# A change to a kernel

A Trainium2 kernel in raw Bass. Each change is traced through the code before it is run; then its result is given, and at the end why.

## The inputs

From the reference program:

~~~python
kernel_name = 'mk_decoder_preln_d2_seqx_r8_617a9c'
~~~

The reference program's inputs, by name, type and shape:

~~~text
x: float32 [8, 256, 128]
ctx_1024: float32 [8, 256, 128]
mask_SxS2_ik0: int32 [256, 256]
L0_attn_A_real: float32 [128]
L0_attn_A_imag: float32 [128]
L0_attn_B: float32 [128, 128]
L0_attn_C: float32 [128, 128]
L0_xattn_Wq: float32 [128, 128]
L0_xattn_bq: float32 [128]
L0_xattn_Wk: float32 [128, 128]
L0_xattn_bk: float32 [128]
L0_xattn_Wv: float32 [128, 128]
L0_xattn_bv: float32 [128]
L0_xattn_Wo: float32 [128, 128]
L0_xattn_bo: float32 [128]
L0_ffn_Wg: float32 [128, 128]
L0_ffn_bg: float32 [128]
L0_ffn_We: float32 [8, 128, 128]
L0_ffn_be: float32 [8, 128]
L1_attn_bv_q: float32 [128]
L1_attn_bv_k: float32 [128]
L1_attn_bv_v: float32 [128]
L1_xattn_Wq: float32 [128, 128]
L1_xattn_bq: float32 [128]
L1_xattn_Wk: float32 [128, 128]
L1_xattn_bk: float32 [128]
L1_xattn_Wv: float32 [128, 128]
L1_xattn_bv: float32 [128]
L1_xattn_Wo: float32 [128, 128]
L1_xattn_bo: float32 [128]
L1_ffn_Wg: float32 [8, 128]
L1_ffn_W1: float32 [8, 256, 128]
L1_ffn_W2: float32 [8, 128, 256]
L1_ffn_W3: float32 [8, 256, 128]
~~~

## The kernel

This version passes the check below. Parts that the changes do not touch are left out, as marked.

~~~python
from contextlib import ExitStack
import concourse.bass as bass
from concourse import mybir
ALU = mybir.AluOpType
ACT = mybir.ActivationFunctionType
AX = mybir.AxisListType
F32 = mybir.dt.float32
BF16 = mybir.dt.bfloat16
I32 = mybir.dt.int32
P = 128
B, S, D = 8, 256, 128
NT = B * S // P
H, HD = 16, 8
E = 8
# ... lines 15 to 60 left out
def decoder(nc, a, out):
    ctx = ExitStack()
    with ctx:
        def sb(name, shape, dt=F32):
            return ctx.enter_context(nc.sbuf_tensor(name, shape, dt))
        def sem(name):
            return ctx.enter_context(nc.semaphore(name))
# ... lines 68 to 71 left out
        score_ps = [bank(f"score_ps{i}") for i in range(2)]
        st_ps = [bank(f"st_ps{i}") for i in range(2)]
        pv_ps = bank("pv_ps")
        work_ps = [bank(f"work_ps{i}") for i in range(3)]
        lane_ps, o_ps, t_ps = work_ps[0:2], pv_ps, work_ps[2]
        quad_ps = [o_ps, t_ps]
        banks = score_ps + st_ps
        def turn_bank(i):
            return (lane_ps + score_ps)[i % 4]
        ident = sb("ident", [P, P])
# ... lines 82 to 106 left out
        wg_pad = sb("wg_pad", [P, 248])
# ... lines 108 to 116 left out
        x_all = sb("x_all", [P, NT, D])
        z6 = sb("z6", [P, NT, D])
# ... lines 119 to 131 left out
        ctx_in = ring("ctx_in", 2, [P, 2, D])
# ... lines 133 to 146 left out
        probs_all = sb("probs_all", [P, 24, S])
        probs = [probs_all[:, 2 * i:2 * i + 2, :] for i in range(12)]
        oT_all = sb("oT_all", [P, 8, S])
        onum, orec = sb("onum", [P, 2, H, 9]), sb("orec", [P, 2, H])
        att, attT = ring("att", 2, [P, 2, D]), ring("attT", 2, [P, S])
        lexp = ring("lexp", 2, [P, 2, D])
# ... lines 153 to 160 left out
        ytmp = ring("ytmp", 2, [P, 2, D])
        zv = ring("zv", 2, [P, 2, D])
# ... lines 163 to 167 left out
        stmp = probs_all[:, 2, :]
        wg_nat = probs_all[0:E, 3, 0:P]
        row_parts = probs_all[0:1, 9:12, :].rearrange("p a n -> p (a n)").bitcast(BF16)[:, 0:9 * P].rearrange(
            "p (s a n) -> p s a n", s=3, a=3)
        row_rest = probs_all[0:1, 13:15, :].rearrange("p a n -> p (a n)")[:, 0:3 * P].rearrange("p (a n) -> p a n", a=3)
        svrow, svs = probs_all[0:1, 4, 0:P], probs_all[0:1, 4, P:S]
        qk_perm = probs_all[0:1, 7:9, :].rearrange("p a (b n) -> p (a b) n", b=2)
        qk_rows = probs_all[0:1, 5:7, :].rearrange("p a (b n) -> p (a b) n", b=2)
        stk_f = stk_all[:, :, :].rearrange("p a n -> p (a n)").bitcast(F32)
        w1T, w3T, w2T = (stk_f[:, 2 * E * P * i:2 * E * P * (i + 1)].rearrange("p (a n) -> p a n", n=P) for i in range(3))
        zT6 = oT_all[:, :, :].rearrange("p a (b n) -> p (a b) n", n=P)
        xgT = z_all[:, :, :].rearrange("p a (b n) -> p (a b) n", n=P)
        xg = probs_all[:, 16:24, :].rearrange("p a (b n) -> p (a b) n", n=P)
# ... lines 181 to 189 left out
        probs_b = probs_all[:, :, :].rearrange("p a n -> p (a n)").bitcast(BF16)
# ... lines 191 to 195 left out
        idpair = sb("idpair", [16, 32 * E])
        idrows = sb("idrows", [16, E, 16], I32)
        ids = sb("ids", [P, 2 * E], I32)
        wslot = sb("wslot", [P, 2 * E])
# ... lines 200 to 207 stand in the diff
        kscr = [dram(f"kscr{i}", (SPLITS, P, S), BF16) for i in range(3)]
        qscr = [dram(f"qscr{i}", (SPLITS, P, S), BF16) for i in range(3)]
# ... lines 210 to 216 stand in the diff
        act_setup, setup_ps, setup_act = sem("act_setup"), sem("setup_ps"), sem("setup_act")
        small_ps, small_read = sem("small_ps"), sem("small_read")
        mask_ready, maskT_psum, mbias_ready = sem("mask_ready"), sem("maskT_psum"), sem("mbias_ready")
        dve_chain = sem("dve_chain")
# ... lines 221 to 250 left out
        rows_out = sem("rows_out")
        zT6_psum, zT6_ready = sem("zT6_psum"), sem("zT6_ready")
        pick_ready, pick_psum = sem("pick_ready"), sem("pick_psum")
        nm_ready, gate_exp = sem("nm_ready"), sem("gate_exp")
        cnt_ready, tot_psum = sem("cnt_ready"), sem("tot_psum")
        moe_turned, moe_wT = sem("moe_turned"), sem("moe_wT")
        hot_low_ready = sem("hot_low_ready")
        hot_tiles, id_psum, idrows_ready = sem("hot_tiles"), sem("id_psum"), sem("idrows_ready")
        ids_stored, ids_ready = sem("ids_stored"), sem("ids_ready")
        ws_added = sem("ws_added")
        gathered = [sem(f"gathered{i}") for i in range(E)]
# ... lines 262 to 269 stand in the diff
                eng.wait_ge(s, v)
        def head_at(h):
            return 64 * (h // 8), h % 8
        def quad_head(q, j):
# ... lines 274 to 287 left out
                ([nat[:, i, :] for i in range(0, 4)], wT[:, 0:4, :]),
                ([nat[:, i, :] for i in range(4, 8)], wT[:, 4:8, :])]
        turn_moe = []
        for src, dst in ((w1n, w1T), (w3n, w3T)):
# ... lines 292 to 298 stand in the diff
            return a[n].rearrange("(o n) -> o n", o=1)
        def col_of(n):
            return a[n].rearrange("(n o) -> n o", o=1)
        N_SMALL = 13
        @block.sync
        def _(sp):
# ... lines 305 to 326 left out
            def store_parts(src_parts, scr, plan, stored):
                slot = 0
                for run in plan:
                    n = len(run)
                    src = src_parts[:, run[0]:run[0] + 1, :].to_broadcast([P, n, S]) if run[0] == run[-1] else \
# ... lines 332 to 358 left out
            def hot_load(b):
                sp.wait_ge(hot_stored, 16 * (b + 1))
                wait(sp, zm_ready, 4 * b)
                sp.dma_start(hotw[:, :, :].rearrange("p e n -> p (e n)"),
                             hotscr[b % 2].rearrange("e n -> (e n)").rearrange("(o n) -> o n", o=1).to_broadcast([P, E * S])
# ... lines 364 to 369 left out
            for step in range(FIRST, END):
# ... lines 371 to 391 left out
                if step == AT["moe_load"]:
                    sp.wait_ge(y_psum[NSSM], B)
                    sp.wait_ge(y_psum[NFF], 2 * B)
# ... lines 395 to 402 stand in the diff
            sp.dma_start(out.rearrange("b (t p) d -> p (b t) d", p=P), x_all[:, :, :]).then_inc(rows_out, 16)
            sp.wait_ge(idrows_ready, 1)
            sp.dma_start(idscr.rearrange("e (h l) -> h e l", l=16), idrows[:, :, :]).then_inc(ids_stored, 16)
# ... lines 406 to 415 stand in the diff
            def step_(ins):
                n[0] += 1
                ins.then_inc(pool_step, 1)
                pool.wait_ge(pool_step, n[0])
            ts, tt = pool.tensor_scalar, pool.tensor_tensor
            step_(pool.memset(ident[:, :], 0.0))
            step_(pool.affine_select(out=ident[:, :], in_=ident[:, :], compare_op=ALU.not_equal, fill=1.0,
# ... lines 423 to 426 left out
            pool.memset(wg_pad[:, :], 0.0).then_inc(pool_const, 1)
            pool.tensor_copy(identb[:, :], ident[:, :])
# ... lines 429 to 454 left out
            def constants_moe():
# ... lines 456 to 466 left out
                step_(pool.tensor_copy(below[:, :].rearrange("p (c e) -> p c e", e=E),
                                       emask[:, :].unsqueeze(1).to_broadcast([P, NT, E])))
# ... lines 469 to 474 left out
            def norm(i, b):
                pool.wait_ge(ln_stats[i], b + 1)
                ts(shift[:, i, b, :], mean_of(i, b), -1.0, None, ALU.mult)
                step_(ts(var_eps[:, i, b, :], mv_all[:, i, b, :, 1], 1e-5, None, ALU.add))
# ... lines 479 to 508 left out
            def masked_part(b):
# ... lines 510 to 512 left out
                tt(em[b % 2][:, :, :, :], mvx[b % 2][:, :, :, :],
                   emx[b % 2][:, :, :].unsqueeze(3).to_broadcast([P, 2, H, 9]), ALU.mult).then_inc(em_ready, 1)
            def add_experts(b):
                pool.wait_ge(relu_done, b + 1)
                tt(xs(b), xs(b), ytmp[b % 2][:, :, :], ALU.add).then_inc(x_ready[NFF], 1)
            def sign_norm(b):
                pool.wait_ge(ln_stats[NSG], b + 1)
                step_(ts(var_eps[:, NSG, b, :], mv_all[:, NSG, b, :, 1], 1e-5, None, ALU.add))
# ... lines 521 to 528 left out
                tt(zv[b % 2][:, :, :], z_sg[b % 2][:, :, :], svb[:, :].unsqueeze(1).to_broadcast([P, 2, P]), ALU.mult)
            def sign_weights(b):
                pool.wait_ge(tanh_done, b + 1)
                step_(ts(aw[b % 2][:, :], aw[b % 2][:, :], 1.0, None, ALU.add))
                tt(aw[b % 2][:, :], aw[b % 2][:, :], halfmask[:, :], ALU.mult).then_inc(aw_ready, 1)
            for step in range(FIRST, END):
# ... lines 535 to 555 left out
                    sign_weights(b)
                for b in due(step, AT["moe_norm"], B):
                    norm(NMOE, b)
                if step == AT["constants"]:
# ... lines 560 to 595 stand in the diff
                return act.activation(o, i, ACT.Copy)
            for i, n in enumerate(("L0_xattn_bq", "L1_xattn_bq", "L0_xattn_bk", "L1_xattn_bk")):
                act.dma_start(qk_rows[:, i, :], row_of(n)).then_inc(ld_small, 16)
            act.dma_start(svrow, row_of("L1_attn_bv_v")).then_inc(ld_small, 16)
# ... lines 600 to 604 left out
            def turned(i):
# ... lines 606 to 611 left out
                copy(dst, src).then_inc(setup_act, 1)
# ... lines 613 to 616 left out
            copy(qk_perm.rearrange("p k (d h) -> p k h d", d=HD), qk_rows.rearrange("p k (h d) -> p k h d", d=HD))
            act.activation(svs, svrow, ACT.Sign).then_inc(act_setup, 1)
            turned(2)
            def norm_apply(i, b, o):
                act.wait_ge(ln_rstd[i], b + 1)
                for t in range(2):
                    ins = act.activation(o[:, t, :], xs(b)[:, t, :], ACT.Identity, bias=shift[:, i, b, t:t + 1],
                                         scale=inv_root[:, i, b, t:t + 1])
                ins.then_inc(z_ready[i], 1)
            def z_turned(i, b, o, ps):
                act.wait_ge(zT_psum[i], b + 1)
                copy(o, ps).then_inc(zT_ready[i], 1)
            def context_turned(b):
                act.wait_ge(ctxT_psum, b + 1)
                copy(ctxT[:, b, :], spot("ctx_turn")).then_inc(ctxT_ready, 1)
            def keys(k):
# ... lines 633 to 637 left out
                copy(columns_of(vx[k % 4], 0, HD),
                     spot("kv_mm")[:, S:2 * S].rearrange("p (t h d) -> p t h d", h=H, d=HD)).then_inc(v_ready, 1)
            def masked_values(b):
                act.wait_ge(mv_psum, b + 1)
                wait(act, em_ready, b - 1)
                copy(mvx[b % 2][:, :, :, :], spot("mv_mm")[:, 0:2 * H * 9]).then_inc(mv_ready, 1)
# ... lines 644 to 648 left out
            def maxima_turned(k):
# ... lines 650 to 652 left out
                copy(mT[k % 2][:, :], spot("max_turn")[0:48, :]).then_inc(m_copied, 1)
            def masked_exp(b):
                act.wait_ge(m_neg, b + 1)
                act.activation(emx[b % 2][:, :, :], emx[b % 2][:, :, :], ACT.Exp).then_inc(emx_ready, 1)
            def exps(n):
# ... lines 658 to 660 left out
                act.activation(probs[n % 12][:, :, :], st_ps[n % 2][:, :], ACT.Exp, scale=SCALE).then_inc(exp_done, 1)
            def evacuate(n):
                act.wait_ge(pv_done, 2 * n + 2)
                copy(oT_all[:, n % 8, :], pv_ps[:, 0:S]).then_inc(o_evac, 1)
            def attention_turned(k):
# ... lines 666 to 668 left out
                copy(attT[k % 2][:, :], spot("att_turn")).then_inc(attT_ready, 1)
            def logits(b):
                act.wait_ge(lg_psum, b + 1)
                wait(act, hot_ready, b - 1)
                copy(lexp[b % 2][:, :, :], spot("ff_logit")).then_inc(lg_copied, 1)
            def logit_exps(b):
                act.wait_ge(lg_max, b + 1)
                wait(act, lg_exp, b)
                for t in range(2):
                    ins = act.activation(ejunk[:, t, :], lexp[b % 2][:, t, :], ACT.Exp,
                                         bias=lmax[b % 2][:, 2 + t:3 + t], accum_out=lmax[b % 2][:, 4 + t:5 + t])
                ins.then_inc(lg_exp, 1)
            def hot_turned(b):
# ... lines 682 to 684 left out
                copy(hotT[b % 2][0:E, :], spot("ff_hturn")[0:E, :])
                copy(hotTb[b % 2][:, :], spot("ff_hturn")[0:E, :]).then_inc(hotT_ready, 1)
            def gated_experts(b):
# ... lines 688 to 690 left out
                for t in range(2):
                    ins = act.activation(ytmp[b % 2][:, t, :], spot("ff_expert")[:, P * t:P * t + P], ACT.Relu,
                                         scale=lmax[b % 2][:, 6 + t:7 + t])
                ins.then_inc(relu_done, 1)
            def signs(b):
# ... lines 696 to 698 left out
                act.activation(qb[b % 2][:, :], spot("sg_turn"), ACT.Sign, scale=sgn[:, 2:3]).then_inc(zT_ready[NSG], 1)
            def tanhs(b):
                act.wait_ge(sg_psum, b + 1)
                wait(act, y_psum[NSG], b - 1)
                act.activation(aw[b % 2][:, :], spot("sg_score")[:, 0:384], ACT.Tanh,
                               scale=2.0 / float(D) ** 0.5).then_inc(tanh_done, 1)
# ... lines 705 to 762 left out
            for j in range(4):
                act.wait_ge(zT6_psum, j + 1)
                copy(zT6[:, 4 * j:4 * j + 4, :], banks[j][:, :]).then_inc(zT6_ready, 1)
            act.wait_ge(nm_ready, 1)
            act.activation(ex[:, :], sc[:, :], ACT.Exp, bias=g[:, 2:3]).then_inc(gate_exp, 1)
            for i in range(len(turn_moe)):
                act.wait_ge(moe_turned, i + 1)
# ... lines 770 to 791 stand in the diff
            tr = nc.tensor.transpose
            pe.wait_ge(pool_const, 1)
            for i, ld, n in ((0, ld_ssm, 32), (1, ld_qk, 64), (2, ld_vo, 64)):
                pe.wait_ge(ld, n)
                for k, s in enumerate(turn[i][0]):
                    ins = tr(banks[i][:, P * k:P * k + P], s, ident[:, :])
                ins.then_inc(setup_ps, 1)
            for t in range(2):
                tr(pv_ps[:, P * t:P * t + P], ident[:, :], ident[:, :])
            pe.wait_ge(ld_small, 16 * N_SMALL)
            pe.wait_ge(act_setup, 1)
            tr(work_ps[2][:, S:S + E], wg_nat, ident[0:E, 0:E])
            for i in range(4):
                mm(work_ps[2][:, S + E + i:S + E + i + 1], qk_perm[:, i, :], ones[0:1, 0:1], start=True, stop=True)
            mm(work_ps[2][:, 384:512], ones[0:1, :], svs, start=True, stop=True)
            pe.wait_ge(setup_act, 3)
            for l in range(2):
                ins = mm(work_ps[2][0:1, P * l:P * l + P], cols[:, CV + l:CV + l + 1], wT[:, WO + l, :], start=True, stop=True)
# ... lines 810 to 817 left out
            def z_turn(i, b, z, item):
                pe.wait_ge(z_ready[i], b + 1)
                ps = take(item, zT_ready[i], b + 1)
                for t in range(2):
                    ins = tr(ps[:, P * t:P * t + P], z[:, t, :], ident[:, :])
                ins.then_inc(zT_psum[i], 1)
            def drive(b):
                pe.wait_ge(zT_ready[NSSM], b + 1)
                ps = take("ssm_drive", wa_ready, b + 1)
                mm(ps[:, :], wT[:, SB, :], zT_ssm[b % 2], start=True, stop=True).then_inc(w_psum, 1)
            def read_state(b):
                pe.wait_ge(h_ready, b + 1)
                ps = take("ssm_read", x_ready[NSSM], b + 1)
                for t in range(2):
                    y = ps[:, P * t:P * t + P]
                    for i in range(2):
                        ins = mm(y, ha[b % 2][:, i, P * t:P * t + P], wT[:, SC, :], start=(i == 0), stop=(i == 1))
                ins.then_inc(y_psum[NSSM], 1)
            def context_turn(b):
                pe.wait_ge(ctx_ld[b % 2], 16 * (b // 2 + 1))
                ps = take("ctx_turn", ctxT_ready, b + 1)
                for t in range(2):
                    ins = tr(ps[:, P * t:P * t + P], ctx_in[b % 2][:, t, :], ident[:, :])
                ins.then_inc(ctxT_psum, 1)
            def keys(k):
# ... lines 843 to 845 left out
                mm(ps[:, 0:S], wT[:, WK + l, :], ctxT[:, b, :], start=True, stop=True)
                for t in range(2):
                    ins = mm(ps[:, S + P * t:S + P * t + P], ctxT[:, b, P * t:P * t + P], wT[:, WV + l, :],
                             start=True, stop=True)
                ins.then_inc(kv_psum, 1)
            def masked_values(b):
# ... lines 852 to 854 left out
                for qt in range(2):
                    for kt in range(2):
                        ins = mm(ps[:, 144 * qt:144 * qt + 144].rearrange("p (h d) -> p h d", d=9),
# ... lines 858 to 860 left out
            def queries(k):
# ... lines 862 to 864 left out
                mm(ps[:, :], wT[:, WQ + l, :], zT_q[k % 2], start=True, stop=True).then_inc(q_psum, 1)
            def score_tile(n):
# ... lines 867 to 871 left out
                for i in range(2):
                    r0, t = head_at(2 * pair + i)
                    ins = mm(score_ps[n % 2][:, S * i:S * i + S], qst[k % 3][r0:r0 + MROW, t, P * qt:P * qt + P],
                             kst[k % 3][r0:r0 + MROW, t, :], start=True, stop=True)
                ins.then_inc(s_psum, 1)
            def max_turn(k):
                pe.wait_ge(m_split, k + 1)
                ps = take("max_turn", m_copied, k + 1)
                for t in range(2):
                    ins = mm(ps[0:48, P * t:P * t + P], mparts[k % 2][:, t, :], identb[:, :], start=True, stop=True)
                ins.then_inc(mT_psum, 1)
            def st_bias(n):
                wait(pe, exp_done, n - 1)
                mm(st_ps[n % 2][:, :], identb[:, :], mbias[:, n % 2, :].unsqueeze(1).to_broadcast([P, 2, S]),
                   start=True, stop=False)
            def st_tile(n):
# ... lines 888 to 894 left out
                for i in range(2):
                    r0, t = head_at(quad_head(s // 4, 2 * (s % 4 // 2) + i))
                    ins = mm(st_ps[n % 2][:, S * i:S * i + S], kst[k % 3][r0:r0 + KROWS, t, P * kt:P * kt + P],
                             qst[k % 3][r0:r0 + KROWS, t, :], start=not masked, stop=(not masked or i == 1))
                ins.then_inc(st_psum, 1)
            def values(n):
# ... lines 901 to 907 left out
                for kt in range(2):
                    for j in range(4):
                        h = quad_head(q, j)
                        ins = mm(pv_ps[32 * j:32 * j + 18, 0:S], vx[k % 4][:, kt, 18 * h - 9 * i:18 * h - 9 * i + 18],
# ... lines 912 to 914 left out
            def turn_out(k):
                pe.wait_ge(o_evac, 2 * k + 2)
                ps = take("out_turn", norm_done, k + 1)
                for t in range(2):
                    for o in range(2):
                        c = S * t + P * o
                        ins = tr(ps[:, c:c + P], oT_all[:, 2 * (k % 4) + o, P * t:P * t + P], ident[:, :])
                ins.then_inc(t_psum, 1)
            def turn_attention(k):
                pe.wait_ge(norm_done, k + 1)
                ps = take("att_turn", attT_ready, k + 1)
                for t in range(2):
                    ins = tr(ps[:, P * t:P * t + P], att[k % 2][:, t, :], ident[:, :])
                ins.then_inc(attT_psum, 1)
            def project(ps, lhs, w, brow):
                mm(ps[:, :], ones3[:, :], rows3[:, brow, :].unsqueeze(1).to_broadcast([P, 2, P]), start=True, stop=False)
                for t in range(2):
                    ins = mm(ps[:, P * t:P * t + P], lhs[:, P * t:P * t + P], w, start=False, stop=(t == 1))
# ... lines 933 to 941 left out
            def mask_turn():
                pe.wait_ge(mask_ready, 1)
                ps = take("mask", mbias_ready, 1)
                for kt in range(2):
                    for qt in range(2):
                        ins = tr(ps[:, S * kt + P * qt:S * kt + P * qt + P], mask[:, qt, P * kt:P * kt + P], ident[:, :])
# ... lines 948 to 954 left out
            def hot_turn(b):
                pe.wait_ge(hot_ready, b + 1)
                ps = take("ff_hturn", hotT_ready, b + 1)
                for t in range(2):
                    ins = tr(ps[0:E, P * t:P * t + P], hot[b % 2][:, t, :], ident[:, :])
                ins.then_inc(hotT_psum, 1)
            def experts(b, t):
                ps = take("ff_expert", relu_done, b + 1) if t == 0 else spot("ff_expert")
                y = ps[:, P * t:P * t + P]
                mm(y, hotT[b % 2][:, P * t:P * t + P], b_exp[:, :], start=True, stop=False)
                for e in range(E):
                    ins = mm(y, zm[:, e, P * t:P * t + P], w_exp[:, e, :], start=False, stop=(e == E - 1))
                ins.then_inc(y_psum[NFF], 1)
            def sign_scores(b):
                pe.wait_ge(zT_ready[NSG], b + 1)
                ps = take("sg_score", tanh_done, b + 1)
                mm(ps[:, 0:S], kb[b % 2][:, 0:P], qb[b % 2][:, :], start=True, stop=True)
                mm(ps[:, S:S + P], kb[b % 2][:, P:S], qb[b % 2][:, P:S], start=True, stop=True).then_inc(sg_psum, 1)
            def sign_out(b):
# ... lines 974 to 976 left out
                mm(ps[:, 0:P], w[:, 0:P], v[:, 0, :], start=True, stop=True)
                mm(ps[:, P:2 * P], w[:, P:S], v[:, 0, :], start=True, stop=False)
                mm(ps[:, P:2 * P], w[:, S:384], v[:, 1, :], start=False, stop=True).then_inc(y_psum[NSG], 1)
# ... lines 980 to 1036 left out
            for j in range(4):
                for k in range(4):
                    ins = tr(banks[j][:, P * k:P * k + P], z6[:, 4 * j + k, :], ident[:, :])
                ins.then_inc(zT6_psum, 1)
            for c in range(NT):
                if c % 4 == 0:
                    pe.wait_ge(zT6_ready, c // 4 + 1)
                ins = mm(o_ps[:, 0:P], wg_pad[:, 120 - E * c:248 - E * c], zT6[:, c, :], start=(c == 0), stop=(c == NT - 1))
            ins.then_inc(pick_psum, 1)
            pe.wait_ge(pick_ready, 1)
            tr(t_ps[0:1, 0:P], g[:, 0:1], ident[:, :]).then_inc(pick_psum, 1)
            pe.wait_ge(pick_ready, 2)
            mm(t_ps[:, 128:129], m8[0:1, P:2 * P], ones[0:1, 0:1], start=True, stop=True)
            mm(t_ps[:, 136:136 + E], ones[0:1, :], m8[0:1, P:P + E], start=True, stop=True).then_inc(pick_psum, 1)
            pe.wait_ge(ld_moe, 48)
            for step_ in range(1 + len(DIGITS)):
                n = 1 if step_ == 0 else 2 ** DIGITS[step_ - 1][1] - 1
                pe.wait_ge(cnt_ready, step_ + 1)
                mm(o_ps[:, 256:256 + n], blockb[:, :], cntb[:, 0:n], start=True, stop=True).then_inc(tot_psum, 1)
                if step_ < len(turn_moe):
                    if step_ >= 4:
                        pe.wait_ge(moe_wT, step_ - 3)
                    for k, src in enumerate(turn_moe[step_][0]):
                        ins = tr(turn_bank(step_)[:, P * k:P * k + P], src, ident[:, :])
                    ins.then_inc(moe_turned, 1)
            pe.wait_ge(pick_ready, 3)
            mm(t_ps[:, 144:145], blockf[:, :], g[:, 20:21], start=True, stop=True)
            mm(t_ps[:, 148:149], below[:, :], cum[:, P - 1:P], start=True, stop=True).then_inc(pick_psum, 1)
            pe.wait_ge(pick_ready, 4)
            mm(t_ps[:, 152:153], below[:, :], cum[:, P - 1:P], start=True, stop=True)
            mm(t_ps[:, 160:160 + E], ones[:, :], g[:, 24:24 + E], start=True, stop=True).then_inc(pick_psum, 1)
            pe.wait_ge(pick_ready, 5)
            tr(t_ps[:, 256:384], pos[:, :], ident[:, :]).then_inc(pick_psum, 1)
            pe.wait_ge(hot_tiles, 3)
            for e in range(E):
                for c in range(NT):
                    n = E * c + e
# ... lines 1074 to 1119 stand in the diff
            def link(ins):
                n[0] += 1
                ins.then_inc(dve_chain, 1)
                dve.wait_ge(dve_chain, n[0])
            ts, tt, stt = dve.tensor_scalar, dve.tensor_tensor, dve.scalar_tensor_tensor
# ... lines 1125 to 1138 left out
            link(ts(v[DR], cols[:, CAR:CAR + 1], -hdt, 1.0, ALU.mult, ALU.add))
            link(tt(v[T0], v[NI], v[NI], ALU.mult))
            link(stt(v[D2], v[DR], v[DR], v[T0], ALU.mult, ALU.add))
            link(dve.reciprocal(v[INV], v[D2]))
            link(ts(v[T1_], cols[:, CAR:CAR + 1], hdt, 1.0, ALU.mult, ALU.add))
            link(stt(v[T2_], v[T1_], v[DR], v[T0], ALU.mult, ALU.subtract))
            link(tt(v[AR], v[T2_], v[INV], ALU.mult))
            link(stt(v[AI], v[NI], 2.0, v[INV], ALU.mult, ALU.mult))
            rdt = DT ** 0.5
            link(stt(v[CR], v[DR], rdt, v[INV], ALU.mult, ALU.mult))
            link(stt(v[CI], v[NI], rdt, v[INV], ALU.mult, ALU.mult))
            link(tt(v[T0], v[AI], v[AI], ALU.mult))
            link(stt(v[T1_], v[AR], v[AR], v[T0], ALU.mult, ALU.add))
            link(ts(v[Z0], v[T1_], 0.0, None, ALU.is_equal))
            tt(v[M2], v[T1_], v[Z0], ALU.add).then_inc(tab_sq, 1)
# ... lines 1154 to 1158 left out
            link(ts(v[T0], v[T0], -0.5, 1.5, ALU.mult, ALU.add))
            link(tt(v[RS], v[RS], v[T0], ALU.mult))
            link(stt(v[UR], v[AR], v[RS], v[Z0], ALU.mult, ALU.add))
            link(tt(v[UI], v[AI], v[RS], ALU.mult))
            link(tt(v[T0], v[AI], v[UI], ALU.mult))
            link(stt(v[R], v[AR], v[UR], v[T0], ALU.mult, ALU.add))
# ... lines 1165 to 1168 left out
            while w < S:
                ts(stmp[:, 0:w], ei[:, 0:w], ui, None, ALU.mult)
                if 2 * w < S:
                    tt(v[T0], ui, ui, ALU.mult)
                    stt(ui2, ur, 2.0, ui, ALU.mult, ALU.mult)
                link(ts(stmp[:, P:P + w], er[:, 0:w], ui, None, ALU.mult))
                if 2 * w < S:
                    stt(ur2, ur, ur, v[T0], ALU.mult, ALU.subtract)
                stt(er[:, w:2 * w], er[:, 0:w], ur, stmp[:, 0:w], ALU.mult, ALU.subtract)
                link(stt(ei[:, w:2 * w], ei[:, 0:w], ur, stmp[:, P:P + w], ALU.mult, ALU.add))
# ... lines 1179 to 1182 left out
            link(stt(t1[:, :], er[:, :], v[CR], stmp, ALU.mult, ALU.subtract))
            link(stt(t2[:, :], esin[:, :], v[CR], t2[:, :], ALU.mult, ALU.add))
            def small_weights():
# ... lines 1186 to 1189 left out
                dve.tensor_copy(wg_pad[:, 120:128], ps[:, S:S + E])
                dve.tensor_copy(svb[:, :], ps[:, 384:512])
                ins = tt(rows[:, 0:2, :], rows[:, 0:2, :], ps[0:1, 0:2 * P].rearrange("p (a n) -> p a n", a=2), ALU.add)
# ... lines 1193 to 1201 left out
            def mask_bias():
                dve.wait_ge(maskT_psum, 1)
                turned = work_ps[2][:, :].rearrange("p (t q) -> p t q", t=2)
                ts(mbar[:, :, :], turned, -1.0, 1.0, ALU.mult, ALU.add)
                ts(mbias[:, :, :], turned, -1.0, -BIG, ALU.add, ALU.mult).then_inc(mbias_ready, 1)
# ... lines 1207 to 1211 left out
            def scan(b, i):
                dve.wait_ge(wa_ready, b + 1)
                ins = dve.tensor_tensor_scan(ga[b % 2][:, i, :], rdec[:, :], wa[b % 2][:, i, :], 0.0, ALU.mult, ALU.add)
                if i == 1:
                    ins.then_inc(scan_done, 1)
            def residual(i, b, ps):
                dve.wait_ge(y_psum[i], b + 1)
                tt(xs(b), xs(b), ps.rearrange("p (t d) -> p t d", t=2), ALU.add).then_inc(x_ready[i], 1)
# ... lines 1220 to 1222 left out
            def maximum(m):
# ... lines 1224 to 1228 left out
                s2 = score_ps[m % 2][:, :].rearrange("p (i k) -> p i k", i=2)
# ... lines 1230 to 1242 left out
            def normalise(k):
# ... lines 1244 to 1249 left out
                if k >= B:
                    dve.wait_ge(em_ready, k - B + 1)
                    link(tt(o4, t4, e4, ALU.add))
                    t4 = o4
                link(dve.reciprocal(r4, t4[:, :, :, HD]))
                tt(a4, t4[:, :, :, 0:HD], r4.unsqueeze(3).to_broadcast([P, 16, 2, HD]), ALU.mult).then_inc(norm_done, 1)
            def logit_max(b):
# ... lines 1257 to 1261 left out
                for t in range(2):
                    ins = stt(lge[:, t, :], lg[:, t, :], lm[:, t:t + 1], iota_rev[:, :], ALU.is_ge, ALU.mult)
# ... lines 1264 to 1276 left out
            def select(b, j):
# ... lines 1278 to 1280 left out
                tt(zm[:, 2 * j:2 * j + 2, :], zT_ff[b % 2].unsqueeze(1).to_broadcast([P, 2, S]),
# ... lines 1282 to 1338 left out
            ts(m8[0:1, P:2 * P].rearrange("p (c e) -> p c e", e=E), m8[0:1, 0:E].unsqueeze(1).to_broadcast([1, NT, E]),
               -1.0, None, ALU.mult).then_inc(pick_ready, 1)
            dve.wait_ge(pick_psum, 3)
            dve.tensor_copy(nm8[:, :], t_ps[:, 136:136 + E])
            dve.tensor_copy(g[:, 2:3], t_ps[:, 128:129]).then_inc(nm_ready, 1)
            room = float(CAP) - 0.5
            ts(eq[:, :], sc[:, :], 0.0, None, ALU.is_ge, ALU.add, accum_out=cntb[:, 0:1]).then_inc(cnt_ready, 1)
# ... lines 1346 to 1348 left out
            link(tt(F[:, 0:width], shifted[:, 0, 0:width], V.to_broadcast([P, width]), ALU.bitwise_xor))
            for k, (b, bits) in enumerate(DIGITS):
                width = 2 ** bits - 1
                for j in range(width):
                    ins = ts(cand[j], sc[:, :], F[:, j:j + 1].bitcast(F32), None, ALU.is_ge, ALU.add,
                             accum_out=cntb[:, j:j + 1])
                ins.then_inc(cnt_ready, 1)
                if k + 1 < len(DIGITS):
                    after = 2 ** DIGITS[k + 1][1] - 1
                    tt(NF[:, 0:after], shifted[:, k + 1, 0:after], V.to_broadcast([P, after]), ALU.bitwise_xor)
                dve.wait_ge(tot_psum, k + 2)
                link(ts(g[:, 44:44 + width], o_ps[:, 256:256 + width], room, None, ALU.is_ge, ALU.add, accum_out=g[:, 47:48]))
                link(ts(DB, g[:, 47:48], float(2 ** b), None, ALU.mult))
                if k + 1 < len(DIGITS):
                    tt(V, V, DB, ALU.bitwise_xor)
                    link(tt(F[:, 0:after], NF[:, 0:after], DB.to_broadcast([P, after]), ALU.bitwise_xor))
# ... lines 1365 to 1367 left out
            ts(sel[:, :], sc[:, :], thr, None, ALU.is_gt, ALU.add, accum_out=g[:, 20:21])
            link(ts(eq[:, :], sc[:, :], thr, None, ALU.is_equal))
            dve.tensor_tensor_scan(cum[:, :], ones[:, :], eq[:, :], 0.0, ALU.mult, ALU.add).then_inc(pick_ready, 1)
            dve.wait_ge(pick_psum, 4)
            ts(g[:, 4:5], t_ps[:, 144:145], -1.0, float(CAP), ALU.mult, ALU.add)
            link(dve.tensor_copy(g[:, 5:6], t_ps[:, 148:149]))
            link(ts(cum[:, :], cum[:, :], g[:, 5:6], g[:, 4:5], ALU.add, ALU.is_le))
            link(tt(eq[:, :], eq[:, :], cum[:, :], ALU.mult))
            link(tt(sel[:, :], sel[:, :], eq[:, :], ALU.add))
            dve.wait_ge(gate_exp, 1)
            dve.tensor_tensor_scan(cum[:, :], ones[:, :], sel[:, :], 0.0, ALU.mult, ALU.add)
            link(dve.tensor_tensor_reduce(eq[:, :], ex[:, :], sel[:, :], 1.0, 0.0, ALU.mult, ALU.add, g[:, 22:23]))
            ts(g[:, 24:24 + E], emask[:, :], g[:, 22:23], None, ALU.mult).then_inc(pick_ready, 1)
            dve.wait_ge(pick_psum, 5)
            dve.reciprocal(rs8[:, :], t_ps[:, 160:160 + E])
            link(dve.tensor_copy(g[:, 6:7], t_ps[:, 152:153]))
            link(stt(pos[:, :], cum[:, :], g[:, 6:7], sel[:, :], ALU.add, ALU.mult))
            ts(pos[:, :], pos[:, :], -1.0, None, ALU.add).then_inc(pick_ready, 1)
# ... lines 1386 to 1391 left out
            every = iota16[:, :].unsqueeze(1).to_broadcast([P, P, 16])
            tt(hot_low, low_f.unsqueeze(2).to_broadcast([P, P, 16]), every, ALU.is_equal).then_inc(hot_low_ready, 1)
            tt(hot_high, high_f.unsqueeze(2).to_broadcast([P, P, 16]), every, ALU.is_equal)
            dve.wait_ge(hot_low_ready, 1)
            tt(place[:, 1, E * TP:P, :].rearrange("p (c e) k -> p c (e k)", e=E),
               hot_low[:, E * TP:P, :].rearrange("p (c e) k -> p c (e k)", e=E),
               tilec[:, TP:NT].unsqueeze(2).to_broadcast([P, NT - TP, E * 16]), ALU.mult).then_inc(hot_tiles, 1)
            dve.wait_ge(id_psum, 1)
# ... lines 1400 to 1427 stand in the diff
        "L1_attn_bv_v", "L1_xattn_Wq", "L1_xattn_bq", "L1_xattn_Wk", "L1_xattn_bk", "L1_xattn_Wv", "L1_xattn_bv",
        "L1_xattn_Wo", "L1_xattn_bo", "L1_ffn_Wg", "L1_ffn_W1", "L1_ffn_W2", "L1_ffn_W3"]
def kernel(**inputs):
    import numpy as _np
# ... lines 1432 to 1440 left out
    out = nc.dram_tensor("out", (B, S, D), F32, kind="ExternalOutput").ap()
# ... lines 1442 to 1444 left out
~~~

## The check

Each version is built for the chip and then run in the instruction-level simulator with its race detector on. The run must end, and the outputs must be finite and agree with the reference within bounds. A version can fail by a data race, a semaphore race, a deadlock, NaN or inf, wrong values, a read of memory that it has not written, or a refusal by the build. The simulator fills memory that was never written with NaN and refuses most reads of bytes that still belong to an earlier tile.

## Change 1, to the kernel above

~~~diff
--- before.py
+++ after.py
@@ -200,8 +200,8 @@
         wlog = sb("wlog", [P, 2 * E])
         nm8 = sb("nm8", [P, E])
         rs8 = sb("rs8", [P, E])
-        act1 = [probs_all[:, 8 + 2 * i:10 + 2 * i, :] for i in range(2)]
-        hT = [probs_all[:, 12 + 2 * i:14 + 2 * i, :] for i in range(2)]
+        act1 = [probs_all[:, 8 + 2 * i, :].rearrange("p (t n) -> p t n", t=2) for i in range(2)]
+        hT = [probs_all[:, 12 + 2 * i, :].rearrange("p (t n) -> p t n", t=2) for i in range(2)]
         ysc = [zT_all[:, i, :].rearrange("p (i c) -> p i c", i=2) for i in range(2)]
         def dram(name, shape, dt):
             return nc.dram_tensor(name, shape, dt, kind="Internal").ap()
@@ -210,7 +210,6 @@
         hotscr = [dram(f"hotscr{i}", (E, S), BF16) for i in range(2)]
         idscr = dram("idscr", (E, CAP), I32)
         zrows = dram("zrows", (B * S, D), F32)
-        odd_sum = dram("odd_sum", (B * S, D), F32)
         ld_tab, ld_x0, ld_ssm, ld_qk, ld_vo = sem("ld_tab"), sem("ld_x0"), sem("ld_ssm"), sem("ld_qk"), sem("ld_vo")
         ld_small, ld_x, ld_ff, ld_moe = sem("ld_small"), sem("ld_x"), sem("ld_ff"), sem("ld_moe")
         pool_const, pool_step, pool_late = sem("pool_const"), sem("pool_step"), sem("pool_late")
@@ -262,8 +261,7 @@
         xgT_psum, xgT_ready, ws_psum, wslot_ready = sem("xgT_psum"), sem("xgT_ready"), sem("ws_psum"), sem("wslot_ready")
         up_psum, tanh1_done, hT_ready = sem("up_psum"), sem("tanh1_done"), sem("hT_ready")
         down_psum, y_ready = sem("down_psum"), sem("y_ready")
-        scattered = [sem(f"scattered{i}") for i in range(2)]
-        merged = sem("merged")
+        scattered = sem("scattered")
         block = ctx.enter_context(nc.Block())
         def wait(eng, s, v):
             if v > 0:
@@ -292,7 +290,8 @@
             turn_moe += [([src[:, i, :] for i in range(4 * j, 4 * j + 4)], dst[:, 4 * j:4 * j + 4, :]) for j in range(4)]
         turn_moe += [([w2n[:, 2 * j + i // 2, P * (i % 2):P * (i % 2) + P] for i in range(4)],
                       w2T[:, 4 * j:4 * j + 4, :]) for j in range(4)]
-        AHEAD_E = E
+        UNITS = 2 * E
+        AHEAD = 7
         TP = 9
         DIGITS = [(b, 2) for b in range(29, 0, -2)] + [(0, 1)]
         def row_of(n):
@@ -395,8 +394,6 @@
                     sp.wait_ge(kv_psum, SLOTS)
                     sp.dma_start(w1n[:, :, :], a["L1_ffn_W1"].rearrange("e (t p) c -> p (e t) c", p=P)).then_inc(ld_moe, 16)
                     sp.dma_start(w3n[:, :, :], a["L1_ffn_W3"].rearrange("e (t p) c -> p (e t) c", p=P)).then_inc(ld_moe, 16)
-                    sp.dma_start(odd_sum.rearrange("(p r) (h d) -> p (r h) d", p=P, h=2),
-                                 wg_pad[:, 0:64].unsqueeze(1).to_broadcast([P, 32, 64])).then_inc(rows_out, 16)
                     sp.dma_start(w2n[:, :, :], a["L1_ffn_W2"].rearrange("e c h -> c e h")).then_inc(ld_moe, 16)
             sp.wait_ge(z_ready[NMOE], B)
             sp.dma_start(zrows.rearrange("(t p) d -> p t d", p=P), z6[:, :, :]).then_inc(rows_out, 16)
@@ -406,10 +403,8 @@
             sp.wait_ge(ids_stored, 16)
             sp.dma_start(ids[:, :].rearrange("p (e i) -> p e i", i=2), idscr.rearrange("e (p i) -> p e i", i=2)
                          ).then_inc(ids_ready, 16)
-            sp.wait_ge(rows_out, 48)
-            sp.wait_ge(scattered[0], 16 * E)
-            sp.wait_ge(scattered[1], 16 * E)
-            sp.wait_ge(merged, 16)
+            sp.wait_ge(rows_out, 32)
+            sp.wait_ge(scattered, 16 * UNITS)
         @block.gpsimd
         def _(pool):
             n = [0]
@@ -560,36 +555,31 @@
                     constants()
                 if step == AT["constants_moe"]:
                     constants_moe()
-            def gather(e):
-                for k in (2 * e, 2 * e + 1):
-                    pool.indirect_dma_start(out=xg[:, k, :], out_offset=None, in_=zrows[:, :],
-                                            in_offset=bass.IndirectOffsetOnAxis(ap=ids[:, k:k + 1], axis=0)
-                                            ).then_inc(gathered[e], 16)
-            def scatter(e):
-                pool.wait_ge(y_ready, e + 1)
-                wait(pool, scattered[e % 2], 32 * (e // 2))
-                for i in range(2):
-                    k = 2 * e + i
-                    pool.indirect_dma_start(out=(out.rearrange("b s d -> (b s) d"), odd_sum)[e % 2],
-                                            out_offset=bass.IndirectOffsetOnAxis(ap=ids[:, k:k + 1], axis=0),
-                                            in_=ysc[e % 2][:, i, :], in_offset=None, compute_op=ALU.add,
-                                            ).then_inc(scattered[e % 2], 16)
+            def gather(u):
+                pool.indirect_dma_start(out=xg[:, u, :], out_offset=None, in_=zrows[:, :],
+                                        in_offset=bass.IndirectOffsetOnAxis(ap=ids[:, u:u + 1], axis=0)
+                                        ).then_inc(gathered[u // 2], 16)
+            def scatter(u):
+                pool.wait_ge(y_ready, u + 1)
+                wait(pool, scattered, 32 * (u // 2))
+                pool.indirect_dma_start(out=out.rearrange("b s d -> (b s) d"),
+                                        out_offset=bass.IndirectOffsetOnAxis(ap=ids[:, u:u + 1], axis=0),
+                                        in_=ysc[u // 2 % 2][:, u % 2, :], in_offset=None, compute_op=ALU.add,
+                                        ).then_inc(scattered, 16)
             pool.wait_ge(hot_low_ready, 1)
             tt(place[:, 1, 0:E * TP, :].rearrange("p (c e) k -> p c (e k)", e=E),
                hot_low[:, 0:E * TP, :].rearrange("p (c e) k -> p c (e k)", e=E),
                tilec[:, 0:TP].unsqueeze(2).to_broadcast([P, TP, E * 16]), ALU.mult).then_inc(hot_tiles, 1)
-            pool.wait_ge(rows_out, 48)
+            pool.wait_ge(rows_out, 32)
             pool.wait_ge(ids_ready, 16)
-            for e in range(AHEAD_E):
-                gather(e)
+            for u in range(AHEAD):
+                gather(u)
             for e in range(E):
-                scatter(e)
-                if e + AHEAD_E < E:
-                    gather(e + AHEAD_E)
-            pool.wait_ge(scattered[0], 16 * E)
-            pool.wait_ge(scattered[1], 16 * E)
-            pool.dma_start(out.rearrange("b (r s) d -> (b r) (s d)", r=16), odd_sum.rearrange("(a s) d -> a (s d)", a=128),
-                           accum_op=ALU.add, max_dma_last_dim=8192).then_inc(merged, 16)
+                scatter(2 * e)
+                scatter(2 * e + 1)
+                for u in (AHEAD + 2 * e, AHEAD + 2 * e + 1):
+                    if u < UNITS:
+                        gather(u)
         @block.scalar
         def _(act):
             def copy(o, i):
@@ -770,22 +760,21 @@
                 copy(turn_moe[i][1], turn_bank(i)[:, :].rearrange("p (k n) -> p k n", n=P)).then_inc(moe_wT, 1)
             act.wait_ge(hot_low_ready, 1)
             act.activation(place[:, 0, :, :], hot_low, ACT.Copy, scale=tokp[:, 0:1]).then_inc(hot_tiles, 1)
-            def turned_in(e):
-                act.wait_ge(xgT_psum, e + 1)
-                copy(xgT[:, 2 * e:2 * e + 2, :], lane_ps[e % 2][:, 0:S]).then_inc(xgT_ready, 1)
-            def gated(e):
-                act.wait_ge(up_psum, e + 1)
-                if e >= 2:
-                    act.wait_ge(hT_ready, e - 1)
-                act.activation(act1[e % 2], score_ps[e % 2][:, :], ACT.Tanh, scale=0.5).then_inc(tanh1_done, 1)
-                act.wait_ge(ws_added, e + 1)
-                act.activation(wslot[:, 2 * e:2 * e + 2], wlog[:, 2 * e:2 * e + 2], ACT.Exp).then_inc(wslot_ready, 1)
+            def turned_in(u):
+                act.wait_ge(xgT_psum, u + 1)
+                copy(xgT[:, u, :], lane_ps[u % 2][:, 0:P]).then_inc(xgT_ready, 1)
+            def gated(u):
+                act.wait_ge(up_psum, u + 1)
+                if u >= 2:
+                    act.wait_ge(hT_ready, u - 1)
+                act.activation(act1[u % 2], score_ps[u % 2][:, 0:S], ACT.Tanh, scale=0.5).then_inc(tanh1_done, 1)
+                act.wait_ge(ws_added, u + 1)
+                act.activation(wslot[:, u:u + 1], wlog[:, u:u + 1], ACT.Exp).then_inc(wslot_ready, 1)
             turned_in(0)
-            turned_in(1)
-            for e in range(E):
-                gated(e)
-                if e + 2 < E:
-                    turned_in(e + 2)
+            for u in range(UNITS):
+                if u + 1 < UNITS:
+                    turned_in(u + 1)
+                gated(u)
         @block.tensor
         def _(pe):
             mm = nc.tensor.matmul
@@ -1074,46 +1063,39 @@
                     ins = mm(st_ps[0][0:16, 32 * e:32 * e + 32].rearrange("p (v k) -> p v k", v=2), hot_high[:, n, :],
                              place[:, :, n, :], start=(c == 0), stop=(c == NT - 1))
             ins.then_inc(id_psum, 1)
-            def down(e):
-                pe.wait_ge(hT_ready, e + 1)
-                if e >= 2:
-                    pe.wait_ge(y_ready, e - 1)
-                for i in range(2):
-                    for t in range(2):
-                        ins = mm(quad_ps[e % 2][:, P * i:P * i + P], hT[e % 2][:, t, P * i:P * i + P],
-                                 w2T[:, 2 * e + t, :], start=(t == 0), stop=(t == 1))
+            def down(u):
+                pe.wait_ge(hT_ready, u + 1)
+                if u >= 2:
+                    pe.wait_ge(y_ready, u - 1)
+                for t in range(2):
+                    ins = mm(quad_ps[u % 2][:, 0:P], hT[u % 2][:, t, :], w2T[:, 2 * (u // 2) + t, :],
+                             start=(t == 0), stop=(t == 1))
                 ins.then_inc(down_psum, 1)
             pe.wait_ge(moe_wT, len(turn_moe))
-            def turn_in(e):
-                pe.wait_ge(gathered[e], 32)
-                if e >= 2:
-                    pe.wait_ge(ws_added, e - 1)
-                for i in range(2):
-                    ins = tr(lane_ps[e % 2][:, P * i:P * i + P], xg[:, 2 * e + i, :], ident[:, :])
-                ins.then_inc(xgT_psum, 1)
-            def score_again(e):
-                pe.wait_ge(xgT_ready, e + 1)
-                for i in range(2):
-                    ins = mm(lane_ps[e % 2][:, S + i:S + i + 1], xgT[:, 2 * e + i, :], wg_pad[:, 120 + e:121 + e],
-                             start=True, stop=True)
-                ins.then_inc(ws_psum, 1)
+            def turn_in(u):
+                pe.wait_ge(gathered[u // 2], 16 if u == 0 else 32)
+                if u >= 2:
+                    pe.wait_ge(ws_added, u - 1)
+                tr(lane_ps[u % 2][:, 0:P], xg[:, u, :], ident[:, :]).then_inc(xgT_psum, 1)
+            def up(u):
+                e = u // 2
+                pe.wait_ge(xgT_ready, u + 1)
+                mm(lane_ps[u % 2][:, S:S + 1], xgT[:, u, :], wg_pad[:, 120 + e:121 + e],
+                   start=True, stop=True).then_inc(ws_psum, 1)
+                if u >= 2:
+                    pe.wait_ge(hT_ready, u - 1)
+                for t in range(2):
+                    mm(score_ps[u % 2][:, P * t:P * t + P], w1T[:, 2 * e + t, :], xgT[:, u, :], start=True, stop=True)
+                    ins = mm(st_ps[u % 2][:, P * t:P * t + P], w3T[:, 2 * e + t, :], xgT[:, u, :], start=True, stop=True)
+                ins.then_inc(up_psum, 1)
             turn_in(0)
-            turn_in(1)
-            for e in range(E):
-                score_again(e)
-                if e >= 2:
-                    pe.wait_ge(hT_ready, e - 1)
-                for t in range(2):
-                    mm(score_ps[e % 2][:, S * t:S * t + S], w1T[:, 2 * e + t, :], xgT[:, 2 * e:2 * e + 2, :],
-                       start=True, stop=True)
-                    ins = mm(st_ps[e % 2][:, S * t:S * t + S], w3T[:, 2 * e + t, :], xgT[:, 2 * e:2 * e + 2, :],
-                             start=True, stop=True)
-                ins.then_inc(up_psum, 1)
-                if e >= 1:
-                    down(e - 1)
-                if e + 2 < E:
-                    turn_in(e + 2)
-            down(E - 1)
+            for u in range(UNITS):
+                up(u)
+                if u + 1 < UNITS:
+                    turn_in(u + 1)
+                if u >= 1:
+                    down(u - 1)
+            down(UNITS - 1)
         @block.vector
         def _(dve):
             n = [0]
@@ -1400,28 +1382,28 @@
             link(dve.tensor_copy(idpair[:, :], st_ps[0][0:16, 0:32 * E]))
             pair = idpair[:, :].rearrange("p (e v k) -> p e v k", v=2, k=16)
             stt(idrows[:, :, :], pair[:, :, 1, :], float(P), pair[:, :, 0, :], ALU.mult, ALU.add).then_inc(idrows_ready, 1)
-            def weigh(e):
-                dve.wait_ge(down_psum, e + 1)
-                dve.wait_ge(wslot_ready, e + 1)
+            def weigh(u):
+                e = u // 2
+                dve.wait_ge(down_psum, u + 1)
+                dve.wait_ge(wslot_ready, u + 1)
                 if e >= 2:
-                    dve.wait_ge(scattered[e % 2], 32 * (e // 2))
-                for i in range(2):
-                    ins = ts(ysc[e % 2][:, i, :], quad_ps[e % 2][:, P * i:P * i + P],
-                             wslot[:, 2 * e + i:2 * e + i + 1], rs8[:, e:e + 1], ALU.mult, ALU.mult)
-                ins.then_inc(y_ready, 1)
-            for e in range(E):
-                dve.wait_ge(ws_psum, e + 1)
-                ts(wlog[:, 2 * e:2 * e + 2], lane_ps[e % 2][:, S:S + 2], nm8[:, e:e + 1], None, ALU.add).then_inc(ws_added, 1)
-                dve.wait_ge(tanh1_done, e + 1)
-                if e >= 2:
-                    dve.wait_ge(down_psum, e - 1)
-                link(stt(act1[e % 2], act1[e % 2], 1.0, score_ps[e % 2][:, :].rearrange("p (t c) -> p t c", t=2),
+                    dve.wait_ge(scattered, 32 * (e - 1))
+                ts(ysc[e % 2][:, u % 2, :], quad_ps[u % 2][:, 0:P], wslot[:, u:u + 1], rs8[:, e:e + 1],
+                   ALU.mult, ALU.mult).then_inc(y_ready, 1)
+            for u in range(UNITS):
+                dve.wait_ge(ws_psum, u + 1)
+                ts(wlog[:, u:u + 1], lane_ps[u % 2][:, S:S + 1], nm8[:, u // 2:u // 2 + 1], None,
+                   ALU.add).then_inc(ws_added, 1)
+                dve.wait_ge(tanh1_done, u + 1)
+                if u >= 2:
+                    dve.wait_ge(down_psum, u - 1)
+                link(stt(act1[u % 2], act1[u % 2], 1.0, score_ps[u % 2][:, 0:S].rearrange("p (t c) -> p t c", t=2),
                          ALU.add, ALU.mult))
-                stt(hT[e % 2], act1[e % 2], 0.5, st_ps[e % 2][:, :].rearrange("p (t c) -> p t c", t=2),
+                stt(hT[u % 2], act1[u % 2], 0.5, st_ps[u % 2][:, 0:S].rearrange("p (t c) -> p t c", t=2),
                     ALU.mult, ALU.mult).then_inc(hT_ready, 1)
-                if e >= 1:
-                    weigh(e - 1)
-            weigh(E - 1)
+                if u >= 1:
+                    weigh(u - 1)
+            weigh(UNITS - 1)
 _INS = ["x", "ctx_1024", "mask_SxS2_ik0", "L0_attn_A_real", "L0_attn_A_imag", "L0_attn_B", "L0_attn_C",
         "L0_xattn_Wq", "L0_xattn_bq", "L0_xattn_Wk", "L0_xattn_bk", "L0_xattn_Wv", "L0_xattn_bv", "L0_xattn_Wo",
         "L0_xattn_bo", "L0_ffn_Wg", "L0_ffn_bg", "L0_ffn_We", "L0_ffn_be", "L1_attn_bv_q", "L1_attn_bv_k",
~~~

### Trace

1. Hunks in order.
 - `act1`, `hT`: [P,2,128] views of probs_all slots 8, 10 and 12, 14 (before: two slots each).
 - `odd_sum`: DRAM tensor removed. `scattered` becomes one semaphore; `merged` removed.
 - `UNITS` = 16, `AHEAD` = 7 replace `AHEAD_E`.
 - sync: the odd_sum fill is removed; `rows_out` waits fall from 48 to 32; the final wait is `scattered` 256.
 - gpsimd: gather and scatter per unit of 128 rows; the merge DMA is removed.
 - scalar: `turned_in` and `gated` per unit.
 - tensor: `down`, `turn_in`, `up` per unit; banks lane_ps, score_ps, st_ps, quad_ps by u % 2.
 - vector: weigh and gating per unit; ysc by e % 2 and u % 2.

2. Do the new views overlap anything live? xg is slots 16 to 23, act1 slots 8 and 10, hT 12 and 14. All lie inside the slots these names held before. A slot has 256 fp32 elements, so "p (t n) -> p t n" with t=2 gives n=128. `score_ps[u % 2][:, 0:S]` has 256 elements too. Shapes and extents agree.

3. rows_out: the printed increments left are zrows (16) and out (16), so 32 is the full total. Removing the odd_sum fill removes exactly the third 16, and both waits changed with it. The scatter therefore still starts after the plain store of x_all into out has landed.

4. Scatter order. Scatter 0 and 1 wait for nothing on `scattered`; 2 and 3 wait for 32; 14 and 15 wait for 224. Before scatter 2e exactly 2e DMAs have been issued, so 32e is their full total. Two accumulates of one expert overlap in time, as they did before. Can they hit the same row? The ids of one expert come from `pos`, a running count over selected tokens, so each slot names a different token. Different experts are separated by the full count, which is what an accumulating DMA needs. The final 256 equals 16 * 16.

5. ysc reuse. weigh(4) has e=2 and waits for 32: scatters 0 and 1, the last readers of ysc[0]. weigh(15) has e=7 and waits for 192, units 0 to 11, whose last reader of ysc[1] is unit 11. Could increments of later scatters fill the count? Scatter 2e-2 itself waits for 32(e-1), so none is in flight before the count stands there. This wait is exact.

6. PSUM lanes. turn_in(2) writes lane_ps[0][:, 0:P] after ws_added 1, the vector read of column S for unit 0. The scalar read of that bank finished before the ws matmul through xgT_ready. In up(u), the ws matmul into the bank waits for xgT_ready u+1, so it does not meet the scalar copy. turn_in(u+1) uses the other lane.

7. PSUM score and st. up(2) waits for hT_ready 1; the stt producing hT for unit 0 is the last reader of st_ps[0], and the linked stt before it read score_ps[0] after the tanh. up(15) waits for 14, covering unit 13. For up(0), st_ps[0] was read for idpair, which precedes idrows, ids, gather 0 and the transpose. down(2) waits for y_ready 1, the weigh(0) read of quad_ps[0]; down(15) waits for 14. These banks close.

8. SBUF rings. act1[0] is rewritten for unit 2 after hT_ready 1. hT[0] is rewritten for unit 2 after down_psum 1, when down(0) has read it. wlog and wslot have one column per unit. xgT and xg have 16 slots with no reuse. The `e` in `w2T[:, 2 * (u // 2) + t, :]` runs 0 to 7, ending at index 15.

9. Deadlock? PE runs turn_in(0), up(0), turn_in(1), up(1), turn_in(2), down(0). ACT runs turned_in(0), turned_in(1), gated(0), turned_in(2), gated(1). turn_in(1) needs only gathers. turn_in(2) needs ws_added 1, which DVE gives before waiting for tanh. turned_in(2) then completes and gated(1) follows. Middle trip u=5: turn_in(6) waits for `gathered[3]` at 32, thus gather 7, issued after scatter 1, which needs y_ready 2 from down(1), issued at u=2. turn_in(8), at u=7, needs gather 9 after scatter 3, so down(3), issued at u=4. turn_in(14) needs gather 15 after scatter 9, so down(9), issued at u=10, while turn_in(14) is issued at u=13. No cycle appears.

10. Gather counts. `.then_inc(gathered[u // 2], 16)` means gathers 0 and 1 both raise gathered[0]. The pool loop `for u in range(AHEAD): gather(u)` issues them back to back with no wait between. The readers wait through `pe.wait_ge(gathered[u // 2], 16 if u == 0 else 32)`. For u=1 to 15 the value is 32, the total of the two gathers of that expert. For u=0 it is 16, half the total. Which increments can meet it?

11. The Trainium skill's DMA page states that a SWDGE DMA runs on 16 engines which each post +1 independently, and that two DMAs in flight sharing a semaphore let a wait for the first one's count pass early, filled by the second's early completions. Here 15 engines of gather 0 plus one of gather 1 make 16. The transpose `tr(lane_ps[u % 2][:, 0:P], xg[:, u, :], ...)` can then read rows of xg[:, 0, :] that have not landed. Does another wait close this? Before turn_in(0) PE waits for moe_wT, which says nothing about the gathers, and `up(0)` comes later. Issue order on the pool queue is no completion order. Nothing printed separates the two gathers. The old code waited for 32 for every expert, so it had no partial count.

12. Weighing. All other waits on shared semaphores use a full total or are fenced by the issuer's own wait. The single partial wait, gathered[0] at 16 with gathers 0 and 1 both in flight, can be met by increments of either DMA. A race detector should name this at the first turn_in, before any value is wrong; the unordered read of xg follows from the same wait. The remaining doubt is whether the simulator completes two DMAs of one queue in order and accepts the count. The forecast is a semaphore race.

Verdict before the run: it fails with a semaphore race (chance of passing: 24 in 100).

### Result

The version failed with a semaphore race.

~~~text
SemaphoreRace: PE (I-6818) waits for semaphore $234 gathered0 >= 16, which can be met by Pool (I-1523) (incremented it to 16) and also by Pool (I-1526) (incremented it to 32): on hardware the wait may pass after either.
~~~

## Trying a fix

Steps 10 and 11 found this fault. PE (I-6818) is `turn_in(0)`; Pool (I-1523) and Pool (I-1526) are gathers 0 and 1, raising gathered0 to 16 and 32. The repair is to count both, which 32 does without another semaphore.

~~~diff
--- before.py
+++ after.py
@@ -1074,5 +1074,5 @@
             pe.wait_ge(moe_wT, len(turn_moe))
             def turn_in(u):
-                pe.wait_ge(gathered[u // 2], 16 if u == 0 else 32)
+                pe.wait_ge(gathered[u // 2], 32)
                 if u >= 2:
                     pe.wait_ge(ws_added, u - 1)
~~~

With 32 the wait is the full total of the two gathers on gathered0, so no partial count remains. Both are issued before any scatter, hence no new deadlock. The `scattered` waits are also partial totals, but each later scatter is issued only after the counted ones have landed. The unit-wise pipeline stays. The remaining risk is a second fault hidden behind the first stop, in the new bank or view reuse or in left-out lines. Chance of passing: 88 in 100.

The patched version passed the check.

The run confirms that waiting for 32 on `gathered[0]` cures the fault: both gathers are counted, and the patched version passes the check; it was not run on a chip. Given up is the start of unit 0's transpose before gather 1 has landed. The rest of the unit-wise change stays. No other printed wait needs mending; the hunks of the change were run together, so none is proven alone. The sentence that calls the `scattered` waits partial totals is too wide. Each wait of the pool asks for all that the scatters of earlier experts raise, and the final 256 is the total of all 16. The vector wait in `weigh` can meet increments that it does not count, and those come from scatters issued after the pool has waited for the same count.

## Why change 1 failed

The rule that decides the case: where DMAs that raise one semaphore can be in flight together, a wait must ask for their full total, because a smaller count does not tell which of them has landed. A DMA that the wait does not count does no harm if its increments are ordered after the wait, or after the increments that the wait counts; gather 1 is ordered after neither. It comes from the Trainium skill's DMA page, and on a chip the harm is real: part of `xg[:, 0, :]` can still be missing when the transpose reads it. No wrong value was shown. Before the change, the wait for 32 at every expert protected these lines.

The trace in hindsight. Steps 10 and 11 decided it. Recounted: the scatter waits of 0 to 224, the final 256, the 192 before `weigh(15)`, and the gathers 7, 9 and 15 released after scatters 1, 3 and 9 all hold. The doubt in step 12, whether the simulator accepts the count for two DMAs of one queue, is settled: it refuses. The pass of the patched version, which leaves the scatter, bank and ring waits alone, bears out steps 4 to 9 as far as the check reaches. Step 4's distinct rows within one expert rested partly on left-out lines around `pos` and the ids.

To carry over. When a wait is lowered so that a consumer can start after the first of several DMAs, list all DMAs that raise that semaphore, and leave out those whose increments are ordered after the wait or after the counted increments; if the waited value is less than the total of the rest, it does not identify the first one, even when they were issued in order from one queue.
